# A change to a kernel

A Trainium2 kernel in raw Bass. Each change is traced through the code before it is run; then its result is given, and at the end why.

## The inputs

From the reference program:

~~~python
kernel_name = 'mk_decoder_preln_d2_seqx_r8_6d664f'
~~~

The reference program's inputs, by name, type and shape:

~~~text
x: float32 [2, 512, 128]
ctx_768: float32 [2, 77, 96]
L0_attn_cons_vec: float32 [16]
L0_attn_Wq: float32 [128, 128]
L0_attn_bq: float32 [128]
L0_attn_Wk: float32 [128, 128]
L0_attn_bk: float32 [128]
L0_attn_Wv: float32 [128, 128]
L0_attn_bv: float32 [128]
L0_attn_cg_W: float32 [128, 16]
L0_attn_cg_b: float32 [16]
L0_attn_am_W: float32 [16, 16]
L0_attn_am_b: float32 [16]
L0_attn_ca_Win: float32 [128, 384]
L0_attn_ca_bin: float32 [384]
L0_attn_ca_Wout: float32 [128, 128]
L0_attn_ca_bout: float32 [128]
L0_attn_mc_Win: float32 [128, 384]
L0_attn_mc_bin: float32 [384]
L0_attn_mc_Wout: float32 [128, 128]
L0_attn_mc_bout: float32 [128]
L0_attn_Wo: float32 [128, 128]
L0_attn_bo: float32 [128]
L0_xattn_Wq: float32 [128, 128]
L0_xattn_bq: float32 [128]
L0_xattn_Wk: float32 [96, 128]
L0_xattn_bk: float32 [128]
L0_xattn_Wv: float32 [96, 128]
L0_xattn_bv: float32 [128]
L0_xattn_Wo: float32 [128, 128]
L0_xattn_bo: float32 [128]
L0_ffn_centroids: float32 [8, 128]
L0_ffn_routing_bias: float32 [8]
L0_ffn_Wfc_r: float32 [8, 512, 128]
L0_ffn_Wproj_r: float32 [8, 128, 512]
L0_ffn_Wfc_sh: float32 [2, 512, 128]
L0_ffn_Wproj_sh: float32 [2, 128, 512]
L1_attn_qkv_w: float32 [384, 128]
L1_attn_qkv_b: float32 [384]
L1_attn_proj_w: float32 [128, 128]
L1_attn_proj_b: float32 [128]
L1_xattn_Wq: float32 [128, 128]
L1_xattn_bq: float32 [128]
L1_xattn_Wk: float32 [96, 128]
L1_xattn_bk: float32 [128]
L1_xattn_Wv: float32 [96, 128]
L1_xattn_bv: float32 [128]
L1_xattn_W1: float32 [128, 256]
L1_xattn_b1: float32 [256]
L1_xattn_W2: float32 [256, 128]
L1_xattn_b2: float32 [128]
L1_ffn_Wg: float32 [16, 128]
L1_ffn_W1: float32 [16, 128, 128]
L1_ffn_W2: float32 [16, 64, 128]
L1_ffn_Ws1: float32 [128, 256]
L1_ffn_Ws2: float32 [128, 128]
~~~

## The kernel

This version passes the check below. Parts that the changes do not touch are left out, as marked.

~~~python
from contextlib import ExitStack
import numpy as np
import concourse.bass as bass
from concourse import mybir
F32 = mybir.dt.float32
BF16 = mybir.dt.bfloat16
F32R = mybir.dt.float32r
ALU = mybir.AluOpType
ACT = mybir.ActivationFunctionType
AX = mybir.AxisListType
P = 128
D = 128
NB, S = 2, 512
NT = NB * S // P
TPB = S // P
HALF = 512
CTX_LEN, CTX_D = 77, 96
# ... lines 18 to 23 left out
    def __init__(self, nc, ctx):
        self.nc, self.ctx, self.made = nc, ctx, {}
# ... lines 26 to 34 left out
class Chain:
    def __init__(self, eng, sem):
        self.eng, self.sem, self.n = eng, sem, 0
    def __call__(self, ins):
        self.n += 1
        ins.then_inc(self.sem, 1)
        self.eng.wait_ge(self.sem, self.n)
class LayerNorm:
    def __init__(self, K, tag, banks=(0, 1)):
        self.K, self.tag, self.banks = K, tag, banks
        self.stats_done = K.sem(f"{tag}_stats_done")
        self.aggr_done = K.sem(f"{tag}_aggr_done")
        self.std_ready = K.sem(f"{tag}_std_ready")
        self.rstd_ready = K.sem(f"{tag}_rstd_ready")
# ... lines 49 to 54 stand in the diff
    def stats(self, dve, b):
        K, nc = self.K, self.K.nc
# ... lines 57 to 61 left out
    def normalise(self, dve, b):
        K, nc = self.K, self.K.nc
        half = slice(b * TPB, (b + 1) * TPB)
        dve.wait_ge(self.std_ready, b + 1)
        nc.vector.reciprocal(K.std[:, 1, half], K.std[:, 0, half]).then_inc(self.rstd_ready, 1)
        dve.wait_ge(self.rstd_ready, b + 1)
        for i in range(b * TPB, (b + 1) * TPB):
            nc.vector.tensor_scalar(K.xn[:, i, :], K.x_tok[:, i, :], K.mv[:, i, 0:1], K.std[:, 1, i:i + 1],
                                    ALU.subtract, ALU.mult).then_inc(self.xn_ready, 1)
    def vector(self, dve):
        K, nc = self.K, self.K.nc
        for b in range(NB):
            self.stats(dve, b)
# ... lines 75 to 81 stand in the diff
        half = slice(b * TPB, (b + 1) * TPB)
        nc.scalar.activation(K.std[:, 0, half], K.mv[:, half, 1], ACT.Sqrt, bias=K.eps[:, :]) \
            .then_inc(self.std_ready, 1)
    def evacuate(self, act, b):
        K, nc = self.K, self.K.nc
        act.wait_ge(self.turned, TPB * (b + 1))
        nc.scalar.copy(K.h_ft[:, b * HALF:(b + 1) * HALF], K.ps[:, self.banks[b], :]).then_inc(self.h_ready, 1)
# ... lines 89 to 92 left out
    def turn(self, pe, b):
        K, nc = self.K, self.K.nc
        for i in range(b * TPB, (b + 1) * TPB):
            pe.wait_ge(self.xn_ready, i + 1)
            nc.tensor.transpose(K.ps[:, self.banks[b], P * (i % TPB):P * (i % TPB) + P], K.xn[:, i, :],
                                K.ident[:, :]).then_inc(self.turned, 1)
# ... lines 99 to 106 stand in the diff
        self.heads, self.hd, self.b, self.key_tiles, self.q0, self.k0 = heads, hd, b, key_tiles, q0, k0
        self.out, self.scale, self.width, self.mparts = out, scale, width, mparts
        self.after = after
        self.after_v = self.after_b = ()
        self.G = len(heads)
        self.keys = sum(n for _, n in key_tiles)
        if self.keys > 512 // self.G:
            self.a_blocks = [([qt], [[j], [j + 1]]) for j in range(0, self.G, 2) for qt in range(TPB)]
        else:
            self.a_blocks = [([qt, qt + 1], [list(range(self.G))] * 2) for qt in range(0, TPB, 2)]
        self.units = [(kt, j) for kt in range(len(key_tiles)) for j in range(self.G)]
    def q_at(self, j, t0, n, more):
# ... lines 119 to 127 stand in the diff
                         32, mparts)
        self.strip = strip
    def q_at(self, j, t0, n, more):
        return self.q[32 * j:32 * j + 32, self.strip, t0:t0 + n]
# ... lines 132 to 138 stand in the diff
    held_lead = 8
    V_LAG, T_LAG = 4, 4
    A_BANK, B_BANK, O_BANK = 0, 4, 7
    def __init__(self, K, tag, jobs, lead, lead_blocks, probs, osb, negmax, prologue=(), extras=None, held=()):
        self.K, self.jobs, self.lead, self.lead_blocks = K, jobs, lead, lead_blocks
# ... lines 144 to 151 left out
        self.o_evacuated = K.sem(f"{tag}_o_evacuated")
        self.o_turned = K.sem(f"{tag}_o_turned")
# ... lines 154 to 159 stand in the diff
        for u, job in enumerate(jobs):
# ... lines 161 to 173 left out
        self.free_at, self.count, self.bank_of, uses = {}, {}, {}, []
# ... lines 175 to 182 left out
        self.count[sem.name] = self.count.get(sem.name, 0) + 1
# ... lines 184 to 189 left out
        order, jobs = self.order, self.jobs
# ... lines 191 to 203 left out
        for first, end in zip(starts, starts[1:]):
# ... lines 205 to 243 left out
        before = self.free_at[step][0]
# ... lines 245 to 256 left out
    def tensor(self, pe):
        K, nc, ps = self.K, self.K.nc, self.K.ps
        for step in self.order:
# ... lines 260 to 264 left out
            if kind == "A":
                tiles, heads = job.a_blocks[i]
# ... lines 267 to 270 left out
                self.slot_free(pe, step)
# ... lines 272 to 281 stand in the diff
                self.slot_free(pe, step)
                for qt in range(TPB):
                    last = nc.tensor.transpose(ps[0:job.G, self.bank_of[step], qt * P:(qt + 1) * P],
                                               self.mx(u)[:, qt, 0:job.G], K.ident[:, :])
                last.then_inc(self.m_turned, 1)
            elif kind == "B":
# ... lines 288 to 294 stand in the diff
                    pe.wait_ge(self.probs_ready, g - self.B_SLOTS + 1)
                start, size = job.key_tiles[kt]
                k0 = job.k0 + start
                nc.tensor.matmul(
                    ps[0:size, self.B_BANK + g % self.B_SLOTS, :], job.k_at(j, k0, size, 2),
                    job.q_at(j, job.q0, S, 2), start=True, stop=True).then_inc(self.b_scores_ready, 1)
            elif kind == "V":
                start, size = job.key_tiles[i]
# ... lines 303 to 324 left out
        nc, ps = self.K.nc, self.K.ps
# ... lines 326 to 369 left out
    def scalar(self, act):
        nc, ps = self.K.nc, self.K.ps
        for step in self.order:
# ... lines 373 to 377 left out
            if kind == "B":
                kt, _ = job.units[i]
                size = job.key_tiles[kt][1]
# ... lines 381 to 388 left out
            elif kind == "M":
# ... lines 390 to 396 stand in the diff
                act.wait_ge(self.pv_done, self.pv_at[u, len(job.key_tiles) - 1] + 1)
                if u >= 2:
                    act.wait_ge(self.o_turned, u - 1)
                nc.scalar.copy(self.osb[:, u % 2, :], ps[:, self.O_BANK, :]).then_inc(self.o_evacuated, 1)
    def sync(self, sp):
        for step in self.order:
# ... lines 403 to 408 left out
            job = self.jobs[u]
# ... lines 410 to 419 stand in the diff
        self.full, self.rest, self.parts = bufs
        self.projected = K.sem(f"{tag}_projected")
# ... lines 422 to 430 left out
        self.stacked = [K.sem(f"{tag}_stacked{i}") for i in range(len(self.cut))]
    def number(self, n, test):
        return sum(bool(test(it)) for it in self.items[:n + 1])
    def _m(self, n):
        return self.cut.index(n)
    def read_when(self, n):
        it = self.items[n]
# ... lines 438 to 441 left out
        if it.get("gated"):
            return self.f_by_dve, self.number(n, lambda x: x.get("gated"))
# ... lines 444 to 450 stand in the diff
        it, slot = self.items[n], self._m(n) % self.slots
        parts = self.parts[:, slot, :]
        if it["parts"] == 3:
            parts = parts.bitcast(BF16)
        return parts[:, i * HALF:i * HALF + it["cols"]]
    def _slot_free(self, eng, n):
        m = self._m(n)
        if m >= self.slots:
            eng.wait_ge(*self.stacked_when(self.cut[m - self.slots]))
    def pe_project(self, pe, n):
        K, nc, it = self.K, self.K.nc, self.items[n]
        bank = self.bank(n)
        if it["kind"] == "v":
            for t, (at, size) in enumerate(it["tiles"]):
                last = nc.tensor.matmul(K.ps[0:size, bank, t * D:(t + 1) * D], it["h"][:, at:at + size], it["w"],
                                        start=True, stop=True, skip_group_check=True)
        else:
            last = nc.tensor.matmul(K.ps[:, bank, 0:it["cols"]], it["w"], it["h"][:, it["t0"]:it["t0"] + it["cols"]],
                                    start=True, stop=True)
        last.then_inc(self.projected, 1)
    def act_first(self, act, n):
        K, nc, it = self.K, self.K.nc, self.items[n]
        if it["kind"] == "v":
            return
        cols = it["cols"]
        product = K.ps[:, self.bank(n), 0:cols]
# ... lines 477 to 483 left out
        full = self.full[:, self._m(n) % self.slots, 0:cols]
# ... lines 485 to 490 left out
        nc.scalar.activation(full, product, ACT.Identity, bias=it["bias"]).then_inc(self.f_by_act, 1)
        nc.scalar.activation(self._part(n, 0), product, ACT.Identity, bias=it["bias"]).then_inc(self.part1_done, 1)
    def act_second(self, act, n):
        nc, it = self.K.nc, self.items[n]
        if it["kind"] in "qk" and it["parts"] == 3:
            act.wait_ge(self.rest_done, self._m(n) + 1)
            nc.scalar.copy(self._part(n, 1), self.rest[:, self._m(n) % self.slots, 0:it["cols"]]) \
                .then_inc(self.part2_done, 1)
    def dve_read(self, dve, n):
        K, nc, it = self.K, self.K.nc, self.items[n]
        bank = self.bank(n)
        if it["kind"] == "v":
            dve.wait_ge(self.projected, n + 1)
            for t, (at, size) in enumerate(it["tiles"]):
# ... lines 505 to 517 left out
    def split(self, eng, ops, first=0, end=None):
# ... lines 519 to 537 left out
    def sp_load(self, sp, n):
        it = self.items[n]
        if it["kind"] not in "qk":
            return
        m, cols, count, hd = self._m(n), it["cols"], it["parts"], it["hd"]
        for part in range(count):
# ... lines 544 to 547 left out
            else:
                sp.wait_ge((self.part2_done, self.part3_done)[part - 1], self.threes(n))
            src, row = self._part(n, part), 0
# ... lines 551 to 559 stand in the diff
def clear_v(ops, chain, v, hd):
    chain(ops.memset(v[:, :, :, :, :].rearrange("p b t h w -> p (b t h w)"), 0.0))
    chain(ops.memset(v[:, :, :, :, hd:hd + 1].rearrange("p b t h w -> p (b t h) w"), 1.0))
# ... lines 563 to 566 left out
def as_f32(ap):
    return ap.bitcast(F32)
def three_passes(nc, out, weights, moving, start, stop):
    for i, (a, b) in enumerate(PASSES):
        last = nc.tensor.matmul(out, weights(a), moving(b), start=(start and i == 0), stop=(stop and i == 2),
# ... lines 572 to 577 left out
def fill_stack(ops, stack, value):
    flat = stack.rearrange("p h t -> p (h t)").bitcast(F32)
    return ops.memset(flat, BF16_ONES if value else 0.0)
def turn_tiles(nc, pe, K, src, bank0, ready, sem, first=0, count=NT):
# ... lines 582 to 591 left out
COLUMNS = ["L0_attn_bq", "L0_attn_bk", "L0_attn_ca_bq", "L0_attn_ca_bk", "L0_attn_mc_bq", "L0_attn_mc_bk",
           "L0_attn_ca_bout", "L0_attn_mc_bout", "L0_attn_cg_b", "L0_attn_am_b", "L0_xattn_bq", "L0_xattn_bk",
           "L1_xattn_bq", "L1_xattn_bk", "L1_attn_bq", "L1_attn_bk", "L1_attn_bv", "L1_xattn_b1a", "L1_xattn_b1b"]
ROWS = ["L0_attn_bv", "L0_attn_ca_bv", "L0_attn_mc_bv", "L0_attn_bo", "L0_xattn_bv", "L0_xattn_bo",
        "L1_attn_proj_b", "L1_xattn_bv", "L1_xattn_b2"]
def decoder_kernel(nc, A, out):
    ctx = ExitStack()
    with ctx:
        K = Kernel()
        K.nc = nc
        K.sem = Sems(nc, ctx)
        def sb(name, shape, dt=F32, where=ctx):
            return where.enter_context(nc.sbuf_tensor(name, shape, dt))
        K.ps = ctx.enter_context(nc.psum_tensor("ps", [P, 8, 512], F32))
        K.x_tok = sb("x_tok", [P, NT, D])
        K.h_ft = sb("h_ft", [P, NB * S])
        K.xn = sb("xn", [P, NT, D])
        K.stats = sb("stats", [P, NT, 6])
        K.mv = sb("mv", [P, NT, 2])
        K.std = sb("std", [P, 2, NT])
        K.eps = sb("eps", [P, 1])
        K.warm = sb("warm", [P, 1])
        K.ident = sb("ident", [P, P])
        K.inv = sb("inv", [P, 64])
        K.gate = sb("gate", [P, HALF])
        y_ft = sb("y_ft", [CTX_D, NB * CTX_LEN])
        tok_a = sb("tok_a", [P, NT, D])
        ft_a = sb("ft_a", [P, NB * S])
        W, col, row = {}, {}, {}
        squares_sb = sb("square_weights", [P, len(SQUARES), D])
        context_sb = sb("context_weights", [CTX_D, len(CONTEXT_WEIGHTS), D])
        columns_sb = sb("bias_columns", [P, len(COLUMNS)])
# ... lines 624 to 636 left out
        routing_b = sb("routing_b", [P, 8])
# ... lines 638 to 641 left out
        x_loaded, w_loaded, ffn0_loaded, rest_loaded = (K.sem(n) for n in (
            "x_loaded", "w_loaded", "ffn0_loaded", "rest_loaded"))
        weights = WeightQuant(K, sb, qkv_w, proj_w)
# ... lines 645 to 653 left out
        ws2 = sb("ws2", [P, D])
        xw1 = sb("xw1", [D, 256])
# ... lines 656 to 661 stand in the diff
        with ExitStack() as st:
# ... lines 663 to 675 stand in the diff
META_W = (0.9 - 0.8) / 0.2 * 0.3
class GatedAttention(Attention):
    def __init__(self, K, stk, stk_prologue, bufs, jobs, lead, prologue, extras, held, W, col, row):
        self.stk, self.stk_prologue, self.W, self.col, self.row = stk, stk_prologue, W, col, row
        self.tok_a, self.tok_b, self.ft_a, self.c_ft = bufs[3:]
# ... lines 681 to 694 left out
        kind, u, i = step
        if kind == "P" and u >= self.stk_prologue:
            return self.stk.read_when(u)
        if kind in "CD":
# ... lines 699 to 706 left out
        K, nc, ps, bank = self.K, self.K.nc, self.K.ps, self.bank_of.get(step)
        kind, b, i = step
# ... lines 709 to 716 left out
        if kind not in "CD":
            return
        half = slice(b * S, (b + 1) * S)
# ... lines 720 to 737 left out
        kind, b, i = step
# ... lines 739 to 742 left out
        elif kind in "CD" and i == 0:
# ... lines 744 to 749 left out
        K, nc = self.K, self.K.nc
        kind, b, i = step
# ... lines 752 to 756 left out
        if kind not in "CD" or i == 0:
            return
        dve.wait_ge(self.mix_ready, self.mix_at[step])
        product = K.ps[:, self.bank_of[step], :]
        half = slice(b * S, (b + 1) * S)
# ... lines 762 to 787 left out
        kind, n, _ = step
# ... lines 789 to 804 left out
    items = []
    def q_or_k(kind, w, b, stack, hd, parts, h=None, **more):
        items.append(dict(kind=kind, w=W["L0_attn_" + w][:, :], bias=col["L0_attn_" + w.replace("W", "b")],
                          h=h or K.h_ft, t0=b * S, cols=S, s0=b * S, stack=stack, hd=hd, parts=parts, **more))
    def v_of(w, b, v, hd, h=None, **more):
        items.append(dict(kind="v", w=W["L0_attn_" + w][:, :], bias=row["L0_attn_" + w.replace("W", "b")],
                          h=h or K.h_ft, cols=S, hd=hd, tiles=[(b * S + t * P, P) for t in range(TPB)],
                          dst=lambda t, size: v[0:size, b, t, :, 0:hd], **more))
    wide_q, wide_k = as_f32(q4[:, :, :]), as_f32(k4[:, :, :])
    for b in range(NB):
        items.append(dict(kind="gate", w=W["L0_attn_cg_W"][:, :], bias=gate_bias[:, :], h=K.h_ft, t0=b * S, cols=S))
# ... lines 816 to 826 left out
    stk = Stacks(K, "stk0", items, 2, stack_buffers(sb, "0", 2, st),
                 lambda n: 2 + n if n < PROLOGUE else att.bank_of["P", n, 0])
# ... lines 829 to 842 left out
    padded = K.sem("padded")
    zero_words, one_words = ft_a[0:24, 0:T // 2], ft_a[0:26, T // 2:T]
    zeros, ones = zero_words.bitcast(BF16), one_words.bitcast(BF16)
    wide_ones = tok_b[0:2, :, :].rearrange("p t d -> p (t d)")
    jobs = []
# ... lines 848 to 851 left out
    jobs[0].after = jobs[0].after + [(padded, 48)]
    def item_steps(first, n, at, extras, gap=2):
# ... lines 854 to 864 left out
    for at, step in ((168, ("C", 1, 0)), (170, ("C", 1, 1)), (172, ("C", 1, 2)), (174, ("P", 17, 0)),
                     (175, ("P", 18, 0))):
# ... lines 867 to 877 left out
    ln = LayerNorm(K, "ln0")
# ... lines 879 to 881 left out
    att.weights = weights
# ... lines 883 to 889 left out
        def _(sp):
            sp.dma_start(K.x_tok[:, 0:TPB, :], x_tiles[:, 0:TPB, :]).then_inc(x_loaded, 16)
            sp.dma_start(squares[:, 0:FIRST_SQUARES, :], A["squares"][:, 0:FIRST_SQUARES, :]).then_inc(w_loaded, 16)
            for tile, name in packed[1:4]:
                src = A[name] if tile.shape[0] == A[name].shape[0] else A[name].broadcast_to(list(tile.shape))
                sp.dma_start(whole(tile), src).then_inc(w_loaded, 16)
            sp.dma_start(squares[:, FIRST_SQUARES:, :], A["squares"][:, FIRST_SQUARES:, :]).then_inc(late_loaded, 16)
            for tile, name in packed[4:]:
                src = A[name] if tile.shape[0] == A[name].shape[0] else A[name].broadcast_to(list(tile.shape))
                sp.dma_start(whole(tile), src).then_inc(late_loaded, 16)
            att.sync(sp)
        @block.scalar
        def _(act):
            act.dma_start(K.x_tok[:, TPB:NT, :], x_tiles[:, TPB:NT, :]).then_inc(x_loaded, 16)
            act.wait_ge(filled_pool, 3)
            act.dma_start(q16[48:72, :, :], zeros.unsqueeze(1).broadcast_to([24, 16, T])).then_inc(padded, 16)
            act.dma_start(k16[48:74, :, :], ones.unsqueeze(1).broadcast_to([26, 16, T])).then_inc(padded, 16)
            act.dma_start(wide_k[96:98, :, :], wide_ones.unsqueeze(1).broadcast_to([2, 4, T])) \
                .then_inc(padded, 16)
            act.wait_ge(w_ident, 1)
            ln.scalar(act)
            act.wait_ge(gate_sum, 2)
            att.scalar(act)
# ... lines 913 to 928 left out
        def _(pe):
            pe.wait_ge(w_ident, 3)
            ln.tensor(pe)
            pe.wait_ge(w_loaded, 16 * 4)
            nc.tensor.matmul(K.ps[:, 7, 0:1], W["L0_attn_am_W"][:, :], W["L0_attn_cons_vec"][:, :],
                             start=True, stop=True).then_inc(gate_ready, 1)
            ln.wait(pe)
            pe.wait_ge(gate_sum, 2)
            att.tensor(pe)
        @block.vector
        def _(dve):
            dve.wait_ge(x_loaded, 32)
            ln.vector(dve)
            dve.wait_ge(gate_ready, 1)
            summed = Chain(dve, gate_sum)
            summed(nc.vector.tensor_tensor(gate_bias[:, :], K.ps[:, 7, 0:1], col["L0_attn_am_b"], ALU.add))
            summed(nc.vector.tensor_tensor(gate_bias[:, :], gate_bias[:, :], col["L0_attn_cg_b"], ALU.add))
            dve.wait_ge(filled_pool, 8)
            att.weight_chain = Chain(dve, K.sem("weights_quantised"))
            att.vector(dve)
# ... lines 949 to 951 left out
        def _(sp):
            att.sync(sp)
        @block.scalar
        def _(act):
            att.scalar(act)
        @block.tensor
        def _(pe):
            att.tensor(pe)
        @block.vector
        def _(dve):
            att.vector(dve)
def add_product(nc, dve, K, bank0, bias_row, done, added):
    for b in range(NB):
        tiles = K.x_tok[:, b * TPB:(b + 1) * TPB, :]
# ... lines 966 to 970 left out
        tiles = K.x_tok[:, b * TPB:(b + 1) * TPB, :]
# ... lines 972 to 990 left out
        def _(sp):
            sp.dma_start(wfc[:, :, :], A["L0_ffn_Wfc"]).then_inc(ffn0_loaded, 16)
            sp.dma_start(wproj[:, :, :], A["L0_ffn_Wproj"]).then_inc(ffn0_loaded, 16)
            sp.dma_start(w1[:, :, :], A["L1_ffn_W1"]).then_inc(rest_loaded, 16)
            sp.dma_start(w2[:, :, :], A["L1_ffn_W2"]).then_inc(rest_loaded, 16)
            sp.dma_start(ws1[:, :], A["L1_ffn_Ws1"]).then_inc(rest_loaded, 16)
            sp.dma_start(ws2[:, :], A["L1_ffn_Ws2"]).then_inc(rest_loaded, 16)
            sp.dma_start(xw1[:, :], A["L1_xattn_W1"]).then_inc(rest_loaded, 16)
            sp.dma_start(xw2[:, :, :], A["L1_xattn_W2"]).then_inc(rest_loaded, 16)
# ... lines 1000 to 1101 left out
class QuantTiles:
    def __init__(self, K, sb):
        self.v = sb("v_q", [P, NB, TPB, 16, 32])
        self.wT = sb("wqT", [P, 4, D])
        self.bias = sb("qkv_bias", [1, 3, D])
        self.ones_row = sb("ones_row", [1, 512])
        self.ones = sb("ones_rows", [6, P])
        self.round = sb("plus_round", [P, 1])
        self.ends = sb("x_ends", [P, 2, NB])
        self.strip = sb("strip_rows", [P, 2, 4, 4])
        self.picked = sb("strip_picked", [P, 2, 4])
        self.bounds = sb("strip_bounds", [P, 2, 2, 4])
        self.ident = sb("ident_bf16", [P, P], BF16)
# ... lines 1115 to 1129 left out
    def bounds_of_strips(self, chain, vec):
# ... lines 1131 to 1134 left out
        for end, size in enumerate((-512.0, 512.0)):
            chain(vec.tensor_scalar(self.bounds[:, 0, end, :], live, size, None, ALU.mult))
            chain(vec.scalar_tensor_tensor(out=self.bounds[:, 1, end, :], in0=live, scalar=size, in1=ones,
                                           op0=ALU.mult, op1=ALU.add))
    def low(self, which, strip):
# ... lines 1140 to 1146 stand in the diff
    hid = sb("hid", [P, SLOTS, 512], F32, st)
    h2 = sb("h2", [P, 2, NB * S], F32R, st)
# ... lines 1149 to 1152 left out
    keys = sb("keys", [P, NT, E], F32, st)
# ... lines 1154 to 1164 left out
    before = {g: max([p for p in range(g) if work[p][1] == b], default=None) for g, (_, b) in enumerate(work)}
    M = FT * len(work)
# ... lines 1167 to 1172 stand in the diff
        if k >= WS:
            act.wait_ge(n["fc_done"], PER * (k - WS + 1))
        nc.scalar.copy(wfc2[:, k % WS, HIGH, :], wfc[:, order[k], :]).then_inc(n["w_high"], 1)
    def cut_low(eng, ops, k):
        eng.wait_ge(n["w_high"], k + 1)
        ops.tensor_tensor(wfc2[:, k % WS, LOW, :], wfc[:, order[k], :], as_f32(wfc2[:, k % WS, HIGH, :]),
                          ALU.subtract).then_inc(n["w_low"], 1)
    with nc.Block() as block:
        @block.tensor
        def _(pe):
# ... lines 1183 to 1200 left out
            def proj(m):
# ... lines 1202 to 1206 left out
                for i in range(TPB):
                    last = nc.tensor.matmul(K.ps[:, y_bank(g), i * P:(i + 1) * P], hid[:, m % SLOTS, i * P:(i + 1) * P],
                                            wproj[:, FT * e + f, :], start=(f == 0 and i == 0), stop=(f == FT - 1),
                                            skip_group_check=True)
                last.then_inc(n["hid_used"], 1)
            for m in range(M + LAG):
# ... lines 1213 to 1218 left out
                if m == BIAS_AT + 4:
                    pe.wait_ge(n["bias_out"], 3)
# ... lines 1221 to 1231 stand in the diff
            def strip_order(tile, source):
                return (tile.rearrange("p (j g d) -> p j g d", j=4, g=4),
                        source.rearrange("p (d g j) -> p j g d", g=4, j=4))
            act.wait_ge(ffn0_loaded, 32)
            cut_high(act, 0)
            ln.scalar(act)
            ln.wait(act)
            for b in range(NB):
                nc.scalar.copy(h2[:, HIGH, b * S:(b + 1) * S], K.h_ft[:, b * S:(b + 1) * S]).then_inc(n["h_high"], 1)
# ... lines 1241 to 1244 left out
            for m in range(M):
# ... lines 1246 to 1254 left out
                if m == BIAS_AT + 1:
                    act.wait_ge(n["bias_turned"], 3)
                    for a in range(2):
                        dst, src = strip_order(Q.bias[:, a, :], K.ps[0:1, 6, a * P:(a + 1) * P])
                        nc.scalar.copy(dst, src).then_inc(n["bias_out"], 1)
                    nc.scalar.copy(Q.bias[:, 2, :], K.ps[0:1, 6, 2 * P:3 * P]).then_inc(n["bias_out"], 1)
                if m == BIAS_AT + 6:
                    act.wait_ge(n["wT_turned"], 4)
                    for a in range(2):
                        dst, src = strip_order(Q.wT[:, a, :], K.ps[:, 6, a * P:(a + 1) * P])
# ... lines 1265 to 1270 stand in the diff
            next_ln.table(act)
# ... lines 1272 to 1274 left out
        def _(pool):
# ... lines 1276 to 1281 stand in the diff
            ln.vector(dve)
            for b in range(NB):
                dve.wait_ge(n["h_high"], b + 1)
                ln.wait(dve)
                half = slice(b * S, (b + 1) * S)
                nc.vector.tensor_tensor(h2[:, LOW, half], K.h_ft[:, half], as_f32(h2[:, HIGH, half]),
                                        ALU.subtract).then_inc(n["h_low"], 1)
# ... lines 1289 to 1318 left out
            def x_ends(b):
                dve.wait_ge(next_ln.h_ready, b + 1)
                half = K.h_ft[:, b * S:(b + 1) * S]
                nc.vector.tensor_reduce(Q.ends[:, 0, b:b + 1], half, AX.X, ALU.min, negate=True).then_inc(n["ends"], 1)
                nc.vector.tensor_reduce(Q.ends[:, 1, b:b + 1], half, AX.X, ALU.max).then_inc(n["ends"], 1)
            dve.wait_ge(n["residual"], NB)
            for g, (e, b) in enumerate(work):
                if g % NB == 0 and g // NB + 2 < len(order):
                    cut_low(dve, nc.vector, g // NB + 2)
                if g == NS * NB:
                    weigh_experts()
                    dve.wait_ge(n["comb_ready"], 1)
# ... lines 1331 to 1336 stand in the diff
                if before[g] is not None:
                    dve.wait_ge(n["y_read"], before[g] + 1)
                y = K.ps[:, y_bank(g), :].rearrange("p (t d) -> p t d", d=D)
                if e >= E:
                    tiles = K.x_tok[:, b * TPB:(b + 1) * TPB, :]
                    nc.vector.tensor_tensor(tiles, tiles, y, ALU.add).then_inc(n["y_read"], 1)
                    continue
                for i in range(TPB):
                    t = b * TPB + i
                    last = nc.vector.scalar_tensor_tensor(out=K.x_tok[:, t, :], in0=y[:, i, :],
# ... lines 1347 to 1356 left out
    def __init__(self, nc, tile, w):
        self.nc, self.tile, self.w = nc, tile, w
# ... lines 1359 to 1394 left out
    def __init__(self, K, sb, qkv_w, proj_w):
        self.K = K
        self.out = sb("weights_quantised", [P, self.COUNT, D])
        self.ranges = [Ranges(K.nc, sb(f"weight_range{a}", [P, 6, 1]), 1) for a in range(self.COUNT)]
        self.src = [qkv_w[:, 0, :], qkv_w[:, 1, :], qkv_w[:, 2, :], proj_w[:, :]]
# ... lines 1400 to 1406 left out
    def __init__(self, K, tag, bank, w, tops, ones):
        self.K, self.bank, self.n, self.tops, self.ones = K, bank, 2 * w, tops, ones
        self.reduced = K.sem(f"{tag}_reduced")
        self.turned = K.sem(f"{tag}_turned")
        self.diagonal = K.sem(f"{tag}_diagonal")
        self.spread = K.sem(f"{tag}_spread")
# ... lines 1413 to 1427 left out
def quantised_attention(K, sb, st, row, Q, tok_a, ft_a, nc):
# ... lines 1429 to 1451 left out
    BANK = (2, 4, 6)
# ... lines 1453 to 1465 left out
    with nc.Block() as block:
# ... lines 1467 to 1586 left out
        def _(pool):
            def values(b):
                pool.wait_ge(n["v_scaled"], b + 1)
                tile = t[:, 2, half(b)]
                qkv_range.ints(nc.gpsimd, tile, tile, 2).then_inc(n["v_ints"], 1)
                pool.wait_ge(n["v_ints"], b + 1)
                nc.gpsimd.tensor_scalar(Q.v[:, b, :, :, 0:8], tile.rearrange("p (t h d) -> p t h d", t=TPB, d=8),
                                        qkv_range.column(Ranges.SCALE, 2), None, ALU.mult).then_inc(n["v_ready"], 1)
# ... lines 1595 to 1602 left out
            for a, scaled, done in ((0, (n["q_scaled"], 2), n["q_ints1"]), (1, (n["k_scaled"], 1), n["k_ints1"])):
                pool.wait_ge(*scaled)
                qkv_range.ints(nc.gpsimd, ints[:, a, half(1)], t[:, a, half(1)], a).then_inc(done, 1)
# ... lines 1606 to 1609 left out
            for g in range(1, 4):
                strips(g, 1)
# ... lines 1612 to 1682 stand in the diff
        @block.tensor
        def _(pe):
            turn_tiles(nc, pe, K, tok_a, 0, None, n["o_turned"])
            pe.wait_ge(rest_loaded, 16 * 6)
            for b in range(NB):
                pe.wait_ge(n["o_out"], b + 1)
                for f in range(2):
                    nc.tensor.matmul(K.ps[:, 2 + 2 * b + f, :], xw1[:, f * P:(f + 1) * P],
                                     ft_a[:, b * S:(b + 1) * S], start=True, stop=True).then_inc(n["h_done"], 1)
# ... lines 1692 to 1700 left out
        def _(act):
            for b in range(NB):
                act.wait_ge(n["o_turned"], TPB * (b + 1))
                nc.scalar.copy(ft_a[:, b * S:(b + 1) * S], K.ps[:, b, :]).then_inc(n["o_out"], 1)
            for b in range(NB):
                for f in range(2):
                    act.wait_ge(n["h_done"], 2 * b + f + 1)
                    nc.scalar.activation(relu[:, f, b * S:(b + 1) * S], K.ps[:, 2 + 2 * b + f, :], ACT.Relu,
                                         bias=col[("L1_xattn_b1a", "L1_xattn_b1b")[f]]).then_inc(n["h_out"], 1)
        @block.vector
        def _(dve):
            add_product(nc, dve, K, 6, row["L1_xattn_b2"], n["y_done"], n["added"])
def experts_silu(K, sb, st, W, w1, w2, ws1, ws2, out, rest_loaded, nc, Q):
    E, NP_ = 16, 8
    ln = LayerNorm(K, "ln5")
    SLOTS, LAG, CUTS, PARTS = 6, 3, 3, 72
# ... lines 1717 to 1842 left out
        def _(sp):
            for b in range(NB):
                sp.wait_ge(n["added"], b + 1)
                sp.dma_start(out[b].rearrange("(t p) d -> p t d", p=P), K.x_tok[:, b * TPB:(b + 1) * TPB, :]) \
                    .then_inc(n["stored"], 16)
            sp.wait_ge(n["stored"], 32)
# ... lines 1849 to 1900 left out
def _layout(np, I):
    A = {"x": I["x"], "ctx_768": np.transpose(I["ctx_768"], (2, 0, 1)).reshape(CTX_D, NB * CTX_LEN)}
# ... lines 1903 to 1979 left out
~~~

## The check

Each version is built for the chip and then run in the instruction-level simulator with its race detector on. The run must end, and the outputs must be finite and agree with the reference within bounds. A version can fail by a data race, a semaphore race, a deadlock, NaN or inf, wrong values, a read of memory that it has not written, or a refusal by the build. The simulator fills memory that was never written with NaN and refuses most reads of bytes that still belong to an earlier tile. The race detector takes semaphore waits and drains, with what follows from them, as order. Queue order serves between TensorE's matmuls and transposes, except in the row-tile case below; on another engine it does not order a compute instruction's write after an earlier compute instruction's read, whatever the distance. It also counts as data races, when nothing orders them, two engines on one PSUM bank and 32-partition quadrant, reads included; two matmuls from different row tiles of one tiling mode into one bank and quadrant; and two Pool instructions in which different Q7 cores both read or both write the same 16 partitions, the cores being counted from each operand's start partition. A wait on an engine's compute instruction covers its earlier compute instructions. Most reads of SBUF or PSUM bytes last written under another tensor's name are refused, padding included.

## Change 1, to the kernel above

~~~diff
--- before.py
+++ after.py
@@ -49,6 +49,7 @@
         self.xn_ready = K.sem(f"{tag}_xn_ready")
         self.turned = K.sem(f"{tag}_turned")
         self.h_ready = K.sem(f"{tag}_h_ready")
+        self.h_by_dve = K.sem(f"{tag}_h_by_dve")
     def table(self, act):
         K, nc = self.K, self.K.nc
         nc.scalar.activation(K.warm[:, :], K.eps[:, :], ACT.Sqrt)
@@ -75,7 +76,7 @@
         for b in range(NB):
             self.normalise(dve, b)
         dve.wait_ge(self.turned, NT)
-        nc.vector.tensor_copy(K.h_ft[:, HALF:2 * HALF], K.ps[:, self.banks[1], :]).then_inc(self.h_ready, 1)
+        nc.vector.tensor_copy(K.h_ft[:, HALF:2 * HALF], K.ps[:, self.banks[1], :]).then_inc(self.h_by_dve, 1)
     def std(self, act, b):
         K, nc = self.K, self.K.nc
         act.wait_ge(self.aggr_done, TPB * (b + 1))
@@ -99,8 +100,11 @@
     def tensor(self, pe):
         for b in range(NB):
             self.turn(pe, b)
+    def wait_half(self, eng, b):
+        eng.wait_ge((self.h_ready, self.h_by_dve)[b], 1)
     def wait(self, eng):
-        eng.wait_ge(self.h_ready, 2)
+        for b in range(NB):
+            self.wait_half(eng, b)
 class Job:
     def __init__(self, q, k, v, rows, heads, hd, b, key_tiles, q0, k0, out, scale, width, mparts, after=()):
         self.q, self.k, self.v, self.rows = q, k, v, rows
@@ -119,9 +123,31 @@
         return self.q[0:self.rows + more, self.heads[j], t0:t0 + n]
     def k_at(self, j, t0, n, more):
         return self.k[0:self.rows + more, self.heads[j], t0:t0 + n]
+    max_dmas = 2
     def max_rows(self, part):
         row, h0 = self.rows + part, self.heads[0]
-        return self.q[row:row + 1, h0:h0 + self.G, self.q0:self.q0 + S]
+        return [(self.q[row:row + 1, h0:h0 + self.G, self.q0:self.q0 + S], slice(0, self.G))]
+    def products(self, heads, q0):
+        return [(c * self.keys, self.keys, self.q_at(j, q0, P, 0), self.k_at(j, self.k0, self.keys, 0))
+                for c, j in enumerate(heads)]
+class PairJob(Job):
+    ROWS, SIDE = 48, 64
+    max_dmas = 4
+    def q_at(self, j, t0, n, more):
+        at, h = self.SIDE * (j % 2), self.heads[j]
+        return self.q[at:at + self.ROWS + more, h // 2, t0:t0 + n]
+    def max_rows(self, part):
+        pair = self.heads[0] // 2
+        return [(self.q[self.SIDE * side + self.ROWS + part:self.SIDE * side + self.ROWS + part + 1,
+                        pair:pair + self.G // 2, self.q0:self.q0 + S], slice(side, self.G, 2)) for side in range(2)]
+class CrossJob(PairJob):
+    def k_at(self, j, t0, n, more):
+        at, h = self.SIDE * (j % 2), self.heads[j]
+        return self.k[at:at + self.ROWS + more, h // 2, j % 2, t0:t0 + n]
+    def products(self, heads, q0):
+        both, first = self.SIDE + self.ROWS, self.heads[0] // 2
+        return [(2 * c * self.keys, 2 * self.keys, self.q[0:both, first + c, q0:q0 + P],
+                 self.k[0:both, first + c, :, self.k0:self.k0 + self.keys]) for c in range(self.G // 2)]
 class StripJob(Job):
     def __init__(self, q, k, v, strip, b, out, scale, mparts):
         super().__init__(q, k, v, 32, list(range(4 * strip, 4 * strip + 4)), 8, b, KEY_TILES, b * S, b * S, out, scale,
@@ -132,7 +158,7 @@
     def k_at(self, j, t0, n, more):
         return self.k[32 * j:32 * j + 32, self.strip, t0:t0 + n]
     def max_rows(self, part):
-        return self.q[8 * (3 - self.strip) + part::32, self.strip, self.q0:self.q0 + S]
+        return [(self.q[8 * (3 - self.strip) + part::32, self.strip, self.q0:self.q0 + S], slice(0, self.G))]
 class Attention:
     A_SLOTS, B_SLOTS, P_SLOTS = 2, 3, 10
     A_PLACES = (0, 1, 1, 2)
@@ -154,6 +180,9 @@
         self.sums_inverted = K.sem(f"{tag}_sums_inverted")
         self.misc_read = K.sem(f"{tag}_misc_read")
         self.m_landed = [K.sem(f"{tag}_m_landed{i}") for i in range(lead + 1)]
+        self.landed_at = []
+        for u, job in enumerate(jobs):
+            self.landed_at.append(16 * job.max_dmas + (self.landed_at[u - lead - 1] if u > lead else 0))
         self.a_at, self.unit_at, self.pv_at = {}, {}, {}
         self.group_end = []
         a = g = v = 0
@@ -272,10 +301,9 @@
                 for half in range(2):
                     bank = self.bank_of[step] + half
                     q0 = job.q0 + tiles[half % len(tiles)] * P
-                    for c, j in enumerate(heads[half]):
-                        last = nc.tensor.matmul(
-                            ps[:, bank, c * job.keys:(c + 1) * job.keys], job.q_at(j, q0, P, 0),
-                            job.k_at(j, job.k0, job.keys, 0), start=True, stop=True, skip_group_check=True)
+                    for at, size, rows, keys in job.products(heads[half], q0):
+                        last = nc.tensor.matmul(ps[:, bank, at:at + size], rows, keys, start=True, stop=True,
+                                                skip_group_check=True)
                 last.then_inc(self.a_scores_ready, 1)
             elif kind == "M":
                 pe.wait_ge(self.a_max_done, self.a_at[u, len(job.a_blocks) - 1] + 1)
@@ -288,7 +316,7 @@
                 kt, j = job.units[i]
                 g = self.unit_at[u, i]
                 if i == 0:
-                    pe.wait_ge(self.m_landed[u % (self.lead + 1)], 32 * (u // (self.lead + 1) + 1))
+                    pe.wait_ge(self.m_landed[u % (self.lead + 1)], self.landed_at[u])
                     for s, value in job.after_b:
                         pe.wait_ge(s, value)
                 if g >= self.B_SLOTS:
@@ -390,7 +418,7 @@
                 slot = u % (self.lead + 1)
                 act.wait_ge(self.m_turned, u + 1)
                 if u > self.lead:
-                    act.wait_ge(self.m_landed[slot], 32 * (u // (self.lead + 1)))
+                    act.wait_ge(self.m_landed[slot], self.landed_at[u - self.lead - 1])
                 nc.scalar.copy(job.mparts[0:job.G, slot, 0, :], ps[0:job.G, self.bank_of[step], :]) \
                     .then_inc(self.m_first_part, 1)
             elif kind == "E":
@@ -410,10 +438,11 @@
             slot = u % (self.lead + 1)
             sp.wait_ge(self.misc_read, self.m_count(u))
             for part in range(2):
-                dst, src = job.max_rows(part), job.mparts[0:job.G, slot, part, :]
-                if src.dtype == F32R:
-                    dst, src = as_f32(dst), as_f32(src)
-                sp.dma_start(dst, src).then_inc(self.m_landed[slot], 16)
+                for dst, which in job.max_rows(part):
+                    src = job.mparts[which, slot, part, :]
+                    if src.dtype == F32R:
+                        dst, src = as_f32(dst), as_f32(src)
+                    sp.dma_start(dst, src).then_inc(self.m_landed[slot], 16)
 class Stacks:
     def __init__(self, K, tag, items, slots, bufs, bank):
         self.K, self.items, self.slots, self.bank = K, items, slots, bank
@@ -444,7 +473,7 @@
         return self.part1_done, self._m(n) + 1
     def stacked_when(self, n):
         parts = self.items[n]["parts"]
-        return self.stacked[self._m(n)], 16 * parts * (parts + 1) // 2
+        return self.stacked[self._m(n)], 16 * parts * (parts + 1) // 2 * (2 if self.items[n].get("pair") else 1)
     def v_when(self, n):
         return self.read_when(n)
     def _part(self, n, i):
@@ -551,9 +580,16 @@
             for size in range(count, 0, -1):
                 if part < size:
                     at = row + hd * (part if it["kind"] == "q" else size - 1 - part)
-                    sp.dma_start(it["stack"][at:at + hd, :, it["s0"]:it["s0"] + cols],
-                                 as_f32(src) if count == 2 else src).then_inc(self.stacked[m], 16)
+                    for dst, rows in stack_places(it, at):
+                        sp.dma_start(dst, as_f32(src) if count == 2 else src[rows, :]).then_inc(self.stacked[m], 16)
                 row += size * hd
+def stack_places(it, at):
+    tokens = slice(it["s0"], it["s0"] + it["cols"])
+    if not it.get("pair"):
+        return [(it["stack"][at:at + it["hd"], :, tokens], slice(0, P))]
+    rows = [slice(PairJob.SIDE * side + at, PairJob.SIDE * side + at + it["hd"]) for side in range(2)]
+    return [(it["stack"][rows[side], :, tokens] if it["kind"] == "q" or len(it["stack"].shape) == 3
+             else it["stack"][rows[side], :, side, tokens], slice(side, P, 2)) for side in range(2)]
 def stack_buffers(sb, tag, slots, where):
     return (sb("full_" + tag, [P, slots, HALF], F32, where), sb("rest_" + tag, [P, slots, HALF], F32, where),
             sb("parts_" + tag, [P, slots, 2 * HALF], F32R, where))
@@ -656,6 +692,7 @@
         xw2 = sb("xw2", [P, 2, D])
         keep = ("ffn0_loaded", "rest_loaded", "f1_stored")
         Q = QuantTiles(K, sb)
+        X = CrossTiles(K, sb, W, col, row, y_ft)
         ffn0 = ExitStack()
         wfc = sb("wfc", [D, 10, 512], F32, ffn0)
         wproj = sb("wproj", [P, 40, D], F32, ffn0)
@@ -663,13 +700,13 @@
             cross_attention_wide(K, sb, st, W, col, row, A, y_ft, tok_a, ft_a,
                                  (wfc, wproj, w1, w2, ws1, ws2, xw1, xw2), ffn0_loaded, rest_loaded)
         with ExitStack() as st:
-            experts_gelu(K, sb, st, W, routing_b, wfc, wproj, ffn0_loaded, nc, Q, weights, columns_sb)
+            experts_gelu(K, sb, st, W, routing_b, wfc, wproj, ffn0_loaded, nc, Q, X, weights, columns_sb)
         K.sem.recycle(keep)
         ffn0.close()
         with ExitStack() as st:
             quantised_attention(K, sb, st, row, Q, tok_a, ft_a, nc)
         with ExitStack() as st:
-            cross_attention_heads(K, sb, st, W, col, row, y_ft, tok_a, ft_a, xw1, xw2, rest_loaded, nc)
+            cross_attention_heads(K, sb, st, W, col, row, X, tok_a, ft_a, xw1, xw2, rest_loaded, nc)
         with ExitStack() as st:
             experts_silu(K, sb, st, W, w1, w2, ws1, ws2, out, rest_loaded, nc, Q)
 CAUSAL_W = 0.7
@@ -1140,7 +1177,77 @@
         return self.bounds[:, which, 0, strip:strip + 1]
     def high(self, which, strip):
         return self.bounds[:, which, 1, strip:strip + 1]
-def experts_gelu(K, sb, st, W, routing_b, wfc, wproj, ffn0_loaded, nc, Q, weights, columns_sb):
+class CrossTiles:
+    def __init__(self, K, sb, W, col, row, y_ft):
+        keys = NB * CTX_LEN
+        self.K, self.W, self.col, self.row, self.y_ft = K, W, col, row, y_ft
+        self.q = sb("qs_x", [P, 8, NB * S], BF16)
+        self.k = sb("ks_x", [P, 8, 2, keys], BF16)
+        self.v = sb("v_x", [P, NB, 1, 16, 32])
+        self.full = sb("full_kx", [P, keys])
+        self.rest = sb("rest_kx", [P, keys])
+        self.parts = sb("parts_kx", [P, 3, keys], BF16)
+        self.n = {x: K.sem("kx_" + x) for x in ("made", "projected", "full", "first", "rest", "second", "third", "v_out",
+                                                "stacked")}
+        self.item = dict(kind="k", stack=self.k, hd=8, parts=3, s0=0, cols=keys, pair=True)
+    MADE = 6
+    def constants(self, pool):
+        ops, chain = self.K.nc.gpsimd, Chain(pool, self.n["made"])
+        chain(ops.memset(self.k[:, :, :, :].rearrange("p c s t -> p (c s t)").bitcast(F32), 0.0))
+        chain(ops.memset(self.k[32:64, :, 0, :], 1.0))
+        chain(ops.memset(self.k[96:128, :, 1, :], 1.0))
+        clear_v(ops, chain, self.v, 8)
+        chain(ops.memset(self.q[32:64, :, :].rearrange("p c t -> p (c t)").bitcast(F32), 0.0))
+    def project(self, pe, bank):
+        K, nc, keys = self.K, self.K.nc, NB * CTX_LEN
+        nc.tensor.matmul(K.ps[:, bank, 0:keys], self.W["L1_xattn_Wk"][:, :], self.y_ft[:, :], start=True, stop=True,
+                         skip_group_check=True).then_inc(self.n["projected"], 1)
+        for b in range(NB):
+            nc.tensor.matmul(K.ps[0:CTX_LEN, bank, 256 + b * D:256 + (b + 1) * D],
+                             self.y_ft[:, b * CTX_LEN:(b + 1) * CTX_LEN], self.W["L1_xattn_Wv"][:, :], start=True,
+                             stop=True, skip_group_check=True).then_inc(self.n["projected"], 1)
+    def first_parts(self, act, bank):
+        K, nc = self.K, self.K.nc
+        act.wait_ge(self.n["projected"], 3)
+        product, bias = K.ps[:, bank, 0:NB * CTX_LEN], self.col["L1_xattn_bk"]
+        nc.scalar.activation(self.full[:, :], product, ACT.Identity, bias=bias).then_inc(self.n["full"], 1)
+        nc.scalar.activation(self.parts[:, 0, :], product, ACT.Identity, bias=bias).then_inc(self.n["first"], 1)
+    def second_part(self, act):
+        act.wait_ge(self.n["rest"], 1)
+        self.K.nc.scalar.copy(self.parts[:, 1, :], self.rest[:, :]).then_inc(self.n["second"], 1)
+    def split(self, pool):
+        ops = self.K.nc.gpsimd
+        pool.wait_ge(self.n["full"], 1)
+        pool.wait_ge(self.n["first"], 1)
+        ops.tensor_tensor(self.rest[:, :], self.full[:, :], self.parts[:, 0, :], ALU.subtract) \
+            .then_inc(self.n["rest"], 1)
+        pool.wait_ge(self.n["rest"], 1)
+        pool.wait_ge(self.n["second"], 1)
+        ops.tensor_tensor(self.parts[:, 2, :], self.rest[:, :], self.parts[:, 1, :], ALU.subtract) \
+            .then_inc(self.n["third"], 1)
+    def values(self, dve, bank):
+        K, nc = self.K, self.K.nc
+        dve.wait_ge(self.n["made"], self.MADE)
+        dve.wait_ge(self.n["first"], 1)
+        bias = self.row["L1_xattn_bv"][0:CTX_LEN, :].rearrange("p (h d) -> p h d", d=8)
+        for b in range(NB):
+            product = K.ps[0:CTX_LEN, bank, 256 + b * D:256 + (b + 1) * D]
+            nc.vector.tensor_tensor(self.v[0:CTX_LEN, b, 0, :, 0:8], product.rearrange("p (h d) -> p h d", d=8), bias,
+                                    ALU.add).then_inc(self.n["v_out"], 1)
+    def load(self, sp):
+        n, loads = self.n, 0
+        sp.wait_ge(n["made"], 3)
+        for part in range(3):
+            sp.wait_ge((n["first"], n["second"], n["third"])[part], 1)
+            row = 0
+            for size in range(3, 0, -1):
+                if part < size:
+                    for dst, rows in stack_places(self.item, row + 8 * (size - 1 - part)):
+                        sp.dma_start(dst, self.parts[rows, part, :]).then_inc(n["stacked"], 16)
+                        loads += 1
+                row += size * 8
+        sp.wait_ge(n["stacked"], 16 * loads)
+def experts_gelu(K, sb, st, W, routing_b, wfc, wproj, ffn0_loaded, nc, Q, X, weights, columns_sb):
     E, NS, FT = 8, 2, 4
     ln = LayerNorm(K, "ln2")
     SLOTS, LAG, WS = 6, 3, 3
@@ -1167,6 +1274,7 @@
     PER = FT * NB
     ROUTING_AT = 2 * FT
     BIAS_AT = 4 * FT
+    CROSS_AT = 6 * FT
     def y_bank(g):
         return g % 2
     def cut_high(act, k):
@@ -1221,11 +1329,16 @@
                     for a in range(WeightQuant.COUNT):
                         nc.tensor.transpose(K.ps[:, 6, a * P:(a + 1) * P], weights.out[:, a, :], K.ident[:, :]) \
                             .then_inc(n["wT_turned"], 1)
+                if m == CROSS_AT:
+                    pe.wait_ge(n["comb_ready"], 1)
+                    X.project(pe, 7)
                 if m == M:
                     pe.wait_ge(n["wT_out"], 3)
                     next_ln.turn(pe, 0)
                 if m >= LAG:
                     proj(m - LAG)
+            pe.wait_ge(X.n["first"], 1)
+            pe.wait_ge(X.n["v_out"], NB)
             next_ln.turn(pe, 1)
         @block.scalar
         def _(act):
@@ -1265,6 +1378,10 @@
                         nc.scalar.copy(dst, src).then_inc(n["wT_out"], 1)
                     nc.scalar.copy(Q.wT[:, 2:4, :], K.ps[:, 6, 2 * P:4 * P].rearrange("p (a d) -> p a d", a=2)) \
                         .then_inc(n["wT_out"], 1)
+                if m == CROSS_AT + 2:
+                    X.first_parts(act, 7)
+                if m == CROSS_AT + 6:
+                    X.second_part(act)
                 if m == M - 4:
                     next_ln.std(act, 0)
             next_ln.evacuate(act, 0)
@@ -1276,6 +1393,11 @@
             cut_low(pool, nc.gpsimd, 0)
             Q.constants(Chain(pool, n["constants"]), nc.gpsimd)
             nc.gpsimd.tensor_copy(Q.ident[:, :], K.ident[:, :]).then_inc(n["constants"], 1)
+            X.constants(pool)
+            X.split(pool)
+        @block.sync
+        def _(sp):
+            X.load(sp)
         @block.vector
         def _(dve):
             run, chain = top2(nc, dve, K, sb, st, "f0", E, keys[:, :, :])
@@ -1331,6 +1453,8 @@
                 if g == 4 * NB:
                     dve.wait_ge(n["constants"], 11)
                     Q.bounds_of_strips(chain, nc.vector)
+                if g == 5 * NB:
+                    X.values(dve, 7)
                 if g == final[1]:
                     x_ends(0)
                 dve.wait_ge(n["hid_used"], FT * (g + 1))
@@ -1612,71 +1736,46 @@
         @block.sync
         def _(sp):
             att.sync(sp)
-def cross_attention_heads(K, sb, st, W, col, row, y_ft, tok_a, ft_a, xw1, xw2, rest_loaded, nc):
-    H, hd, NK = 16, 8, CTX_LEN
+def cross_attention_heads(K, sb, st, W, col, row, X, tok_a, ft_a, xw1, xw2, rest_loaded, nc):
+    NK = CTX_LEN
     ln = LayerNorm(K, "ln4")
-    qs = sb("qs_x", [96, H, NB * S], BF16, st)
-    ks = sb("ks_x", [96, H, NB * NK], BF16, st)
-    v = sb("v_x", [P, NB, 1, H, 32], F32, st)
     relu = sb("relu_x", [P, 2, NB * S], F32, st)
-    filled, padded = K.sem("x1_filled"), K.sem("x1_padded")
-    zeros = sb("zeros_x", [24, NB * S], BF16, st)
-    items = [dict(kind="k", w=W["L1_xattn_Wk"][:, :], bias=col["L1_xattn_bk"], h=y_ft, t0=0, cols=NB * NK, stack=ks,
-                  hd=hd, parts=3, s0=0),
-             dict(kind="v", w=W["L1_xattn_Wv"][:, :], bias=row["L1_xattn_bv"], h=y_ft, cols=NB * D, hd=hd,
-                  tiles=[(b * NK, NK) for b in range(NB)],
-                  dst=lambda t, size: v[0:size, t, 0, :, 0:hd])]
+    items = [dict(kind="q", w=W["L1_xattn_Wq"][:, :], bias=col["L1_xattn_bq"], h=K.h_ft, t0=b * S, cols=S, stack=X.q,
+                  hd=8, parts=3, s0=b * S, pair=True) for b in range(NB)]
+    stk = Stacks(K, "stkx", items, 2, stack_buffers(sb, "x", 2, st), lambda n: 4 + n)
+    mparts = sb("mparts_x", [4, 5, 2, 512], BF16, st)
+    jobs = [CrossJob(X.q, X.k, X.v, PairJob.ROWS, list(range(g, g + 4)), 8, b, [(0, NK)], b * S, b * NK, tok_a,
+                     8.0 ** -0.5, 32, mparts) for b in range(NB) for g in (0, 4, 8, 12)]
     for b in range(NB):
-        items.append(dict(kind="q", w=W["L1_xattn_Wq"][:, :], bias=col["L1_xattn_bq"], h=K.h_ft, t0=b * S, cols=S,
-                          stack=qs, hd=hd, parts=3, s0=b * S))
-    stk = Stacks(K, "stkx", items, 3, stack_buffers(sb, "x", 3, st), lambda n: 2 + n)
-    every = range(len(items))
-    mparts = sb("mparts_x", [4, 5, 2, 512], BF16, st)
-    jobs = [Job(qs, ks, v, 72, list(range(g, g + 4)), 8, b, [(0, NK)], b * S, b * NK, tok_a, 8.0 ** -0.5, 32, mparts)
-            for b in range(NB) for g in (0, 4, 8, 12)]
-    for b in range(NB):
-        jobs[4 * b].after = [(padded, 16), stk.stacked_when(0), stk.stacked_when(2 + b), stk.v_when(1)]
+        jobs[4 * b].after = [stk.stacked_when(b)]
     att = Attention(K, "attx", jobs, 4, 6, *attention_buffers(sb, "x", st))
     with nc.Block() as block:
         @block.gpsimd
         def _(pool):
-            fill = Chain(pool, filled)
-            fill(nc.gpsimd.memset(zeros[:, :], 0.0))
-            fill(fill_stack(nc.gpsimd, ks[:, :, :], 1))
-            stk.split(pool, nc.gpsimd, 0, 1)
-            clear_v(nc.gpsimd, fill, v, hd)
             stk.split(pool, nc.gpsimd, 1)
         @block.sync
         def _(sp):
-            sp.wait_ge(filled, 1)
-            sp.dma_start(qs[48:72, :, :], zeros[:, :].unsqueeze(1).broadcast_to([24, H, NB * S])).then_inc(padded, 16)
-            sp.wait_ge(filled, 2)
-            for i in every:
+            for i in range(NB):
                 stk.sp_load(sp, i)
             att.sync(sp)
         @block.tensor
         def _(pe):
-            for i in range(2):
-                stk.pe_project(pe, i)
             ln.tensor(pe)
-            ln.wait(pe)
-            for i in (2, 3):
-                stk.pe_project(pe, i)
+            for b in range(NB):
+                ln.wait_half(pe, b)
+                stk.pe_project(pe, b)
             att.tensor(pe)
         @block.scalar
         def _(act):
-            stk.act_first(act, 0)
-            stk.act_second(act, 0)
             ln.scalar(act)
-            for i in (2, 3):
-                stk.act_first(act, i)
-                stk.act_second(act, i)
+            for b in range(NB):
+                stk.act_first(act, b)
+                stk.act_second(act, b)
             att.scalar(act)
         @block.vector
         def _(dve):
             ln.vector(dve)
-            dve.wait_ge(filled, 4)
-            stk.dve_read(dve, 1)
+            stk.split(dve, nc.vector, 0, 1)
             att.vector(dve)
     n = {k: K.sem("x1_" + k) for k in ("o_turned", "o_out", "h_done", "h_out", "y_done", "added")}
     with nc.Block() as block:
~~~

### Trace

1. Hunks in order.
   - LayerNorm: new semaphore `h_by_dve`. The DVE copy of half 1 increments it, and `wait` becomes two waits of 1.
   - Job, PairJob, CrossJob, StripJob: `max_rows` returns a list, `products` gives the A operands, and 48 rows sit at partitions 0 and 64.
   - Attention: `landed_at` replaces `32 * (...)`; the A loop uses `products`; `sync` loops over `max_rows`.
   - Stacks: `stacked_when` doubles for pairs; `sp_load` goes through `stack_places`.
   - decoder_kernel: persistent `X = CrossTiles(...)`, with tiles `qs_x`, `ks_x`, `v_x`, `full_kx`, `rest_kx`, `parts_kx`.
   - experts_gelu: K/V projection in bank 7 at m=24, ACT at m=26 and 30, DVE at g=10, Pool constants and split, and a new sync block.
   - cross_attention_heads: two q items, banks 4 and 5, item 0 split on DVE and item 1 on Pool.

2. LayerNorm. Does any wait lose its increment? `vector` ends with `.then_inc(self.h_by_dve, 1)`, and ACT's `evacuate` raises `h_ready`. `wait` now needs `h_ready` 1 and `h_by_dve` 1, each with a single producing engine. `x_ends(b)` waits on `next_ln.h_ready` for b+1=2. That object is driven piecewise with `next_ln.evacuate(act, 0)`; its half-1 evacuation falls in left-out lines, which this diff does not alter.

3. `landed_at`, with lead=4 and 8 CrossJobs. u=0..4 give 64 and u=5..7 give 128. `sync` issues 2 parts x 2 sides = 4 DMAs = 64 per job. ACT at u=5 waits `landed_at[0]` = 64 on slot 0, the complete total. A base job gives 32, then 64, matching the old formula. Closed.

4. Pair layout. The old destination `stack[at:at+hd, :, tokens]` of 8x16 rows took 128 source rows, so a source row is 16*d + h. Rows `side::2` are then d-major over h//2, 64 rows into `[8, 8, tokens]`. `max_rows` takes `mparts[side::2]`, heads side and side+2, into pairs 0 and 1. Both agree with `h // 2` and `j % 2`.

5. The A product reads q partitions 0:112. Is any of that unwritten? Loads fill 0:48 and 64:112, and the Pool memset of `self.q[32:64, ...]` leaves 48:64 zero. For side 0 the keys hold ones in rows 48:64 and zeros in 64:112; for side 1 they hold zeros in 0:64. Max rows reach q rows 48 and 49 only after A of the same job, and each job owns its pairs and tokens. Output columns `2 * c * 77` plus side*77 equal j*77. Two pairs give 308 columns, within 512.

6. B operands start at partition 0 or 64 with 50 rows, so successive matmuls use different row tiles. They go to banks 4 + g%3, and reuse waits `probs_ready`. The A matmuls span both sides in one instruction, so two row tiles never meet in one A bank. The `more=2` rows of k (48:50 and 112:114) are ones. Closed.

7. CrossTiles in experts_gelu.
   - Pool: the `made` count is 3 k memsets + 2 in `clear_v` + 1 q memset = 6 = `MADE`. Each `Chain` call waits, so changed start partitions of Pool writes are ordered.
   - PE: at m=24 it waits `comb_ready`. DVE reaches that at g=4, after `hid_used` 16, which proj(15) supplied at m=18. There is no cycle.
   - Bank 7: ACT reads after `projected` 3, DVE reads after `first` 1, and `next_ln.turn(pe, 1)` waits `first` and `v_out` 2. The Trainium skill's PSUM page makes reads by two engines on one bank and quadrant a collision; `dve.wait_ge(self.n["first"], 1)` separates them. The bank's earlier readers are in left-out lines.
   - Split: `rest` waits `full` and `first`; the third part waits `second`. ACT issues `second_part` at m=30 and Pool needs nothing later, so no hang.
   - `load`: 3+2+1 = 6 places x 2 sides = 12 DMAs, and it waits 192. The k memsets are covered by `made` 3.

8. Space and semaphore names. The new persistent tiles take 16384 + 4928 + 4096 + 616 + 616 + 924 = 27564 bytes per partition. The other live tiles are partly left out, so no total can be formed. `X.n` is used only before `K.sem.recycle(keep)`.

9. cross_attention_heads, PSUM. Item 1's product sits in bank 5, while job 0's B unit 1 writes bank 5, and of the two items' `stacked` semaphores job 0 waits only `stacked_when(0)`. Is ACT's read of item 1 ordered before it? B first waits `m_landed[0]`. That DMA carries the max part that ACT copied in its M step, queued after `act_first(1)`; a wait on an ACT instruction covers its earlier ones. Closed by `pe.wait_ge(self.m_landed[...], self.landed_at[u])`.

10. The split. Formerly both `stk.split` calls ran on Pool. Now `stk.split(dve, nc.vector, 0, 1)` takes item 0 and `stk.split(pool, nc.gpsimd, 1)` takes item 1. The body is left out, but `rest_done` and `part3_done` are waited as single counters: `act.wait_ge(self.rest_done, self._m(n) + 1)` and `sp.wait_ge((self.part2_done, self.part3_done)[part - 1], self.threes(n))`. ACT makes only parts 1 and 2, so the third part comes from the split. Item 1 needs a count of 2, one from each engine.

11. Can `rest_done` >= 1 be met by Pool? ACT runs first(0), second(0), first(1), second(1). Pool's rest for item 1 needs ACT's first(1), which follows the wait for 1. So that wait can only see DVE's increment. Closed.

12. Can `part3_done` >= 1 be met by Pool? SP waits it before sending part 2 of item 0.
    - DVE's third part of item 0 needs ACT's second(0).
    - Pool's third part of item 1 needs ACT's second(1), which needs `rest_done` 2, which needs Pool's rest(1) after first(1).
    - None of these needs DVE's third part of item 0. With 2 slots, item 1 takes slot 1, so `_slot_free` adds no wait. PE's second projection waits only `h_by_dve`, raised before the DVE split.
    
    After second(0), the DVE subtract and the chain first(1), rest(1), second(1), third(1) therefore run unordered. SP may still be at its wait for 1 when Pool's increment arrives, and nothing orders Pool's increment after that wait. Either engine's increment can meet it. The Trainium skill's architecture page says engines run in parallel and synchronize only through semaphores, so the usual lead of DVE is no order.

13. Remaining: `stacked_when` for a pair is 16*3*4//2*2 = 192, equal to 12 DMAs. Each item has its own `stacked` semaphore, and `jobs[0]` and `jobs[4]` wait them. The V and K tiles of `X` precede this block.

14. Ranking. Layout, counts and bank 7 hold as printed. The space total stays open. The one fault found is `part3_done`, shared by DVE and Pool while SP waits for 1. It is a property of the order graph rather than of timing, so a race detector should report it even where the values come out right. Forecast: a semaphore race in cross_attention_heads.

Verdict before the run: it fails with a semaphore race (chance of passing: 19 in 100).

### Result

The version failed with a semaphore race.

~~~text
SemaphoreRace: SP (I-6174) waits for semaphore $172 stkx_part3_done >= 1, which can be met by DVE (I-6731) (incremented it to 1) and also by Pool (I-6158) (incremented it to 2): on hardware the wait may pass after either.
~~~

## Trying a fix

Step 12 found this fault: SP (I-6174) waits `stkx_part3_done` >= 1, met by DVE (I-6731) or Pool (I-6158). A repair must order Pool's increment after DVE's; one Pool wait for DVE's count does so and keeps the split on two engines.

~~~diff
--- before.py
+++ after.py
@@ -1753,4 +1753,5 @@
         @block.gpsimd
         def _(pool):
+            pool.wait_ge(stk.part3_done, 1)
             stk.split(pool, nc.gpsimd, 1)
         @block.sync
~~~

Pool's own increment follows its new wait, so only DVE can meet that wait, and Pool's later increment is ordered after the one SP counted. No cycle arises: DVE's third part needs ACT's first and second part of item 0 only. Counts and space stay the same. The remaining risk is a second fault hidden behind this message, above all in the left-out body of `split` or in the pair layout; the trace found none there. Chance of passing: 86 in 100.

The patched version passed the check.

The run confirms that the new Pool wait removes the race; it did not run on a chip. The patch cures the fault but adds more order than needed: Pool's whole split of item 1 now follows DVE's of item 0, and that overlap is given up. "must order Pool's increment after DVE's" is false: a semaphore per engine would do. "only" is false: DVE's third part also follows `ln.vector(dve)`.

## Why change 1 failed

The deciding rule, which the message applies: an increment that a wait did not count must be ordered after the wait or after the counted increments. Before the change both splits ran on Pool, so one engine's sequence gave that order. A chip is exposed too: if Pool finished first, SP would send item 0's third part before DVE wrote it. That order was not run.

The trace in hindsight. The forecast of the trace was right. Step 12 decided it. The recounts hold: `landed_at` 64 and 128, `made` 6, 12 loads and 192, 27564 bytes, 308 columns.

Steps 10 to 12 rested on the left-out body of `split`, and step 9 on the left-out `m_count`. The patched version keeps the change's allocation, so its pass settles step 8's open space total. It also shows bank 7, the pair layout and the A operands accepted by the simulator.

To carry over. When work that one engine did for several items is divided between two engines, check every counting semaphore both now raise: a wait for less than the full count needs every increment it does not count ordered after that wait or after the increments it counted, or a semaphore per engine.
